# A change to a kernel

A Trainium2 kernel in Tile for eight cores. Each change is traced through the code before it is run; then its result is given, and at the end why.

## The inputs

From the reference program:

~~~python
kernel_name = 'mk_seq_postln_d1_jaxref_r8_a51fd0'
~~~

The reference program's inputs, by name, type and shape, before any split over the cores:

~~~text
L0_attn_x: bfloat16 [4, 1024, 128]
L0_attn_w_aq: bfloat16 [128, 8, 128]
L0_attn_w_ak: bfloat16 [128, 8, 128]
L0_attn_w_av: bfloat16 [128, 8, 128]
L0_attn_w_ao: bfloat16 [8, 128, 128]
L0_ffn_w1_w: bfloat16 [512, 128]
L0_ffn_w1_s: bfloat16 [512]
L0_ffn_w2_w: bfloat16 [512, 128]
L0_ffn_w2_s: bfloat16 [512]
L0_ffn_h1_w: bfloat16 [512, 512]
L0_ffn_h1_s: bfloat16 [512]
L0_ffn_h2_w: bfloat16 [512, 512]
L0_ffn_h2_s: bfloat16 [512]
L0_ffn_w3_w: bfloat16 [128, 512]
L0_ffn_w3_s: bfloat16 [128]
~~~

## The kernel

This version passes the check below. Lines that stand in the diff are not repeated here, as marked.

~~~python
# ... lines 1 to 5 stand in the diff
    PhysicalAddress,
    get_dma_mask_from_physical,
    logical_to_physical_core_id,
)
F32 = mybir.dt.float32
# ... lines 11 to 27 stand in the diff
    ang = freq[:, None] * pos[None, :]
    cos = np.cos(ang)
    sin = np.sin(ang)
    tab = np.zeros((128, 2, 2, 512), np.float64)
    for half in range(2):
        c = cos[:, half * 512 : half * 512 + 512]
        s = sin[:, half * 512 : half * 512 + 512]
        tab[:64, half, 0] = c
        tab[64:, half, 0] = c
        tab[:64, half, 1] = -s
        tab[64:, half, 1] = s
    ident = np.eye(128)
    pair = np.zeros((128, 2, 128))
    for r in range(8):
        for a in range(16):
            pair[r * 16 + a, 0, (r // 2) * 16 + a] = 1
            pair[r * 16 + a, 1, 64 + (r // 2) * 16 + a] = 1
    jj, ii = np.meshgrid(np.arange(128), np.arange(128), indexing="ij")
    mask = np.where(jj > ii, -1e30, 0.0)
# ... lines 47 to 52 stand in the diff
    x = ins["L0_attn_x"]
# ... lines 54 to 78 stand in the diff
        wq = const.tile([128, 512], BF16, name="wq")
# ... lines 80 to 362 stand in the diff
~~~

## The check

Each version is built for the chip and then run in the instruction-level simulator with its race detector on. The run must end, and the outputs must be finite and agree with the reference within bounds. A version can fail by a data race, a semaphore race, a deadlock, NaN or inf, wrong values, a read of memory that it has not written, or a refusal by the build. The simulator fills memory that was never written with NaN and refuses most reads of bytes that still belong to an earlier tile. Tile gives a tile its slot at its first write; tiles of one tag take their slots in the order in which the code first writes them, while other ready work may be reordered; a deadlock over slots is found when the kernel is built. The race detector takes semaphore waits and drains, with what follows from them, as order. Queue order serves between TensorE's matmuls and transposes, except in the row-tile case below; on another engine it does not order a compute instruction's write after an earlier compute instruction's read, whatever the distance. It also counts as data races, when nothing orders them, two engines on one PSUM bank and 32-partition quadrant, reads included; two matmuls from different row tiles of one tiling mode into one bank and quadrant; and two Pool instructions in which different Q7 cores both read or both write the same 16 partitions, the cores being counted from each operand's start partition. A wait on an engine's compute instruction covers its earlier compute instructions. Most reads of SBUF or PSUM bytes last written under another tensor's name are refused, padding included.

## Change 1, to the kernel above

~~~diff
--- before.py
+++ after.py
@@ -1,5 +1,6 @@
 import numpy as np
 import ml_dtypes
+from contextlib import ExitStack
 import concourse.bass as bass
 from concourse import mybir
 from concourse.libnrt import (
@@ -11,17 +12,24 @@
 BF16 = mybir.dt.bfloat16
 ACT = mybir.ActivationFunctionType
 ALU = mybir.AluOpType
+ENG = mybir.EngineType
 NH = 4
 T = 1024
 EPS = 1e-5
+ALL = ("core_a", "core_b", "hbm")
+CHUNKS = {"X": (4, 4), "Y": (2, 2), "Z": (0, 2)}
 def input_shard_spec():
-    return {
+    spec = {
         "L0_attn_x": (("core_a", "core_b"), None, None),
         "L0_attn_w_aq": (None, "hbm", None),
         "L0_attn_w_ak": (None, "hbm", None),
         "L0_attn_w_av": (None, "hbm", None),
         "L0_attn_w_ao": ("hbm", None, None),
     }
+    for n in ("w1", "w2", "h1", "h2", "w3"):
+        spec[f"L0_ffn_{n}_w"] = (ALL, None)
+        spec[f"L0_ffn_{n}_s"] = (ALL,)
+    return spec
 def _tables():
     pos = np.arange(T, dtype=np.float64)
     freq = np.power(10000.0, -np.arange(64, dtype=np.float64) / 64)
@@ -47,6 +55,33 @@
     small = np.concatenate([ident, pair.reshape(128, 256), mask], axis=1)
     bf = ml_dtypes.bfloat16
     return np.ascontiguousarray(tab.reshape(128, 2048)).astype(bf), small.astype(bf)
+def _pack(q0, nq, nheads):
+    pieces = []
+    for h in range(nheads):
+        for J in range(q0 + nq):
+            i0 = max(0, J - q0)
+            pieces.append((h, J, i0, (nq - i0) * 128))
+    banks = []
+    for p in pieces:
+        for b in banks:
+            if b[0] + p[3] <= 512:
+                b[1].append((*p[:3], b[0]))
+                b[0] += p[3]
+                break
+        else:
+            banks.append([p[3], [(*p[:3], 0)]])
+    tiles = []
+    for n in range(0, len(banks), 2):
+        two = sorted(banks[n : n + 2], key=lambda b: -b[0])
+        items, width = [], 0
+        for k, b in enumerate(two):
+            items += [(h, J, i0, k * 512 + o) for h, J, i0, o in b[1]]
+            width = k * 512 + b[0]
+        if len(two) == 2 and two[0][0] < 512:
+            tiles.append(([(h, J, i0, o) for h, J, i0, o in items], width, two[0][0]))
+        else:
+            tiles.append((items, width, 512))
+    return tiles
 def kernel(tc, ins, outs):
     nc = tc.nc
     out = outs[0]
@@ -54,25 +89,33 @@
     tab_np, small_np = _tables()
     tab_d = nc.inline_tensor(tab_np, name="rope_tab")
     small_d = nc.inline_tensor(small_np, name="small_tab")
-    from contextlib import ExitStack
+    V, G = nc.vector, nc.gpsimd
     es = ExitStack()
     with es:
         const = es.enter_context(tc.tile_pool(name="const", bufs=1))
         work = es.enter_context(tc.tile_pool(name="work", bufs=2))
         dram = es.enter_context(tc.tile_pool(name="dram", bufs=1, space=bass.MemoryType.DRAM))
-        psum = es.enter_context(tc.tile_pool(name="psum", bufs=3, space=bass.MemoryType.PSUM))
-        psum_pv = es.enter_context(tc.tile_pool(name="psum_pv", bufs=1, space=bass.MemoryType.PSUM))
-        rx = [const.tile([128, 4, 128], BF16, name=f"rx{g}") for g in range(2)]
-        snd = [const.tile([128, 4, 128], BF16, name=f"snd{g}") for g in range(2)]
-        fin = [const.tile([128, 2, 128], BF16, name=f"fin{g}") for g in range(2)]
-        gat = [dram.tile([4, 512, 128], BF16, name=f"gat{g}") for g in range(2)]
+        ps_s = es.enter_context(tc.tile_pool(name="ps_s", bufs=2, space=bass.MemoryType.PSUM))
+        ps_r = es.enter_context(tc.tile_pool(name="ps_r", bufs=2, space=bass.MemoryType.PSUM))
+        ps_v = es.enter_context(tc.tile_pool(name="ps_v", bufs=1, space=bass.MemoryType.PSUM))
+        rx, snd, fin, gat = {}, {}, {}, {}
+        for c, (q0, nq) in CHUNKS.items():
+            rx[c] = const.tile([128, nq, 128], BF16, name=f"rx{c}")
+            snd[c] = const.tile([128, nq, 128], BF16, name=f"snd{c}")
+            fin[c] = const.tile([128, nq // 2, 128], BF16, name=f"fin{c}")
+            gat[c] = dram.tile([4, nq * 128, 128], BF16, name=f"gat{c}")
+        wmine = const.tile([128, 704], BF16, name="wmine")
+        wall = const.tile([128, 8, 704], BF16, name="wall")
         cc = es.enter_context(
             tc.collective(
                 replica_groups=[list(range(8))],
-                shared_outs=[rx[0][:], rx[1][:], gat[0][:], gat[1][:]],
-                sems=4,
+                shared_outs=[*(t[:] for t in rx.values()), *(t[:] for t in gat.values()), wall[:]],
+                sems=7,
             )
         )
+        sem_rx = dict(zip("XYZ", cc.sems[0:3]))
+        sem_gat = dict(zip("XYZ", cc.sems[3:6]))
+        sem_w = cc.sems[6]
         small = const.tile([128, 512], BF16, name="small")
         tab = const.tile([128, 2, 2, 512], BF16, name="tab")
         xn = const.tile([128, 8, 128], BF16, name="xn")
@@ -80,283 +123,336 @@
         wk = const.tile([128, 512], BF16, name="wk")
         wv = const.tile([128, 512], BF16, name="wv")
         wo = const.tile([128, 4, 128], BF16, name="wo")
+        w12 = const.tile([128, 128], BF16, name="w12")
+        h12 = const.tile([128, 512], BF16, name="h12")
+        w3n = const.tile([16, 512], BF16, name="w3n")
+        s12 = const.tile([128, 1], BF16, name="s12")
+        sh12 = const.tile([128, 1], BF16, name="sh12")
+        s3 = const.tile([16, 1], BF16, name="s3")
         ident = small[:, 0:128]
+        maskT = small[:, 384:512]
         xr = x[0].rearrange("(k p) m -> p k m", p=128)
+        col = lambda n: ins[f"L0_ffn_{n}_s"][:].rearrange("(p o) -> p o", o=1)
+        nc.sync.dma_start(out=xn[:, 0:4], in_=xr[:, 0:4])
         nc.scalar.dma_start(out=small[:], in_=small_d[:])
-        nc.sync.dma_start(out=xn[:], in_=xr)
+        nc.sync.dma_start(out=xn[:, 4:8], in_=xr[:, 4:8])
         nc.scalar.dma_start(out=wk[:], in_=ins["L0_attn_w_ak"][:].rearrange("m h d -> m (h d)"))
-        nc.sync.dma_start(out=wq[:], in_=ins["L0_attn_w_aq"][:].rearrange("m h d -> m (h d)"))
         nc.sync.dma_start(out=tab[:, 0], in_=tab_d[:, 0:1024])
+        nc.scalar.dma_start(out=wq[:], in_=ins["L0_attn_w_aq"][:].rearrange("m h d -> m (h d)"))
         nc.sync.dma_start(out=tab[:, 1], in_=tab_d[:, 1024:2048])
         nc.scalar.dma_start(out=wv[:], in_=ins["L0_attn_w_av"][:].rearrange("m h d -> m (h d)"))
-        nc.scalar.dma_start(out=wo[:], in_=ins["L0_attn_w_ao"][:].rearrange("h d m -> d h m"))
-        wn = {}
-        sc = {}
-        for name, ni in (("w1", 128), ("w2", 128), ("h1", 512), ("h2", 512)):
-            t = const.tile([128, 4, ni], BF16, name=f"{name}n")
-            nc.sync.dma_start(out=t[:], in_=ins[f"L0_ffn_{name}_w"][:].rearrange("(c p) i -> p c i", p=128))
-            s = const.tile([128, 4], BF16, name=f"{name}s")
-            with nc.allow_non_contiguous_dma(reason="small scale vector"):
-                nc.gpsimd.dma_start(out=s[:], in_=ins[f"L0_ffn_{name}_s"][:].rearrange("(c p) -> p c", p=128))
-            wn[name], sc[name] = t, s
-        w3n = const.tile([128, 512], BF16, name="w3n")
+        nc.sync.dma_start(out=wo[:], in_=ins["L0_attn_w_ao"][:].rearrange("h d m -> d h m"))
+        nc.sync.dma_start(out=h12[0:64], in_=ins["L0_ffn_h1_w"][:])
+        nc.sync.dma_start(out=h12[64:128], in_=ins["L0_ffn_h2_w"][:])
+        nc.sync.dma_start(out=w12[0:64], in_=ins["L0_ffn_w1_w"][:])
+        nc.sync.dma_start(out=w12[64:128], in_=ins["L0_ffn_w2_w"][:])
         nc.sync.dma_start(out=w3n[:], in_=ins["L0_ffn_w3_w"][:])
-        w3s = const.tile([128, 1], BF16, name="w3s")
-        with nc.allow_non_contiguous_dma(reason="small scale vector"):
-            nc.gpsimd.dma_start(out=w3s[:], in_=ins["L0_ffn_w3_s"][:].rearrange("(p o) -> p o", o=1))
+        with nc.allow_non_contiguous_dma(reason="small scale vectors"):
+            G.dma_start(out=s12[0:64], in_=col("w1"))
+            G.dma_start(out=s12[64:128], in_=col("w2"))
+            G.dma_start(out=sh12[0:64], in_=col("h1"))
+            G.dma_start(out=sh12[64:128], in_=col("h2"))
+            G.dma_start(out=s3[:], in_=col("w3"))
+        mhalf = const.tile([128, 2, 1], F32, name="mhalf")
+        G.memset(mhalf[:], -0.5)
+        vp = const.tile([128, 8, 4, 130], BF16, name="vp")
+        G.memset(vp[:, :, :, 128:130], 1.0)
         xT = const.tile([128, 1024], BF16, name="xT")
-        for hf in range(2):
-            pt = psum.tile([128, 512], BF16, name="pt", tag="big")
-            for k in range(4):
-                nc.tensor.transpose(pt[:, k * 128 : k * 128 + 128], xn[:, hf * 4 + k, :], ident)
-            nc.vector.tensor_copy(xT[:, hf * 512 : hf * 512 + 512], pt[:])
-        wsw = {}
-        for nm, w in (("k", wk), ("q", wq)):
-            t = const.tile([128, 4, 2, 64], BF16, name=f"wsw{nm}")
-            wv4 = w[:].rearrange("m (h two d) -> m h two d", h=4, two=2)
-            nc.vector.tensor_copy(t[:, :, 0, :], wv4[:, :, 1, :])
-            nc.vector.tensor_copy(t[:, :, 1, :], wv4[:, :, 0, :])
-            wsw[nm] = t
         rot = {
             "q": const.tile([128, 4, 1024], BF16, name="qr"),
             "k": const.tile([128, 4, 1024], BF16, name="kr"),
         }
         wraw = {"q": wq, "k": wk}
-        def rope(kind, h, hf, via_act=False, add=None):
-            pr = psum.tile([128, 2, 512], F32, name="pr", tag="big")
+        wsw = {}
+        wvT = const.tile([128, 512], BF16, name="wvT")
+        wvo = const.tile([128, 512], BF16, name="wvo")
+        def xpose(hf):
+            pt = ps_r.tile([128, 512], BF16, name="pt", tag="r")
+            for k in range(4):
+                nc.tensor.transpose(pt[:, k * 128 : k * 128 + 128], xn[:, hf * 4 + k, :], ident)
+            V.tensor_copy(xT[:, hf * 512 : hf * 512 + 512], pt[:])
+        def swap_halves(kind):
+            t = const.tile([128, 4, 2, 64], BF16, name=f"wsw{kind}")
+            w4 = wraw[kind][:].rearrange("m (h two d) -> m h two d", h=4, two=2)
+            V.tensor_copy(t[:, :, 0, :], w4[:, :, 1, :])
+            V.tensor_copy(t[:, :, 1, :], w4[:, :, 0, :])
+            wsw[kind] = t
+        def rope(kind, h, hf, add=G):
             rhs = xT[:, hf * 512 : hf * 512 + 512]
-            nc.tensor.matmul(pr[:, 0, :], lhsT=wraw[kind][:, h * 128 : h * 128 + 128], rhs=rhs, start=True, stop=True)
-            nc.tensor.matmul(pr[:, 1, :], lhsT=wsw[kind][:, h].rearrange("m a d -> m (a d)"), rhs=rhs, start=True, stop=True)
             tt = work.tile([128, 2, 512], BF16, name="ropet", bufs=3)
-            src = pr
-            if via_act:
-                src = work.tile([128, 2, 512], BF16, name="ropes", bufs=3)
-                nc.scalar.copy(out=src[:], in_=pr[:])
-            nc.vector.tensor_tensor(out=tt[:], in0=src[:], in1=tab[:, hf], op=ALU.mult)
-            (add or nc.gpsimd).tensor_tensor(
-                out=rot[kind][:, h, hf * 512 : hf * 512 + 512], in0=tt[:, 0, :], in1=tt[:, 1, :], op=ALU.add
-            )
-        vp = const.tile([128, 8, 4, 130], BF16, name="vp")
-        nc.gpsimd.memset(vp[:, :, :, 128:130], 1.0)
-        wvo = const.tile([128, 512], BF16, name="wvo")
+            def raw():
+                pr = ps_r.tile([128, 512], F32, name="pr", tag="r")
+                nc.tensor.matmul(pr[:], lhsT=wsw[kind][:, h].rearrange("m a d -> m (a d)"), rhs=rhs, start=True, stop=True)
+                sw = work.tile([128, 512], BF16, name="ropes", bufs=3)
+                nc.scalar.copy(out=sw[:], in_=pr[:])
+                V.tensor_tensor(out=tt[:, 1], in0=sw[:], in1=tab[:, hf, 1], op=ALU.mult)
+            def swp():
+                pr = ps_r.tile([128, 512], F32, name="pr", tag="r")
+                nc.tensor.matmul(pr[:], lhsT=wraw[kind][:, h * 128 : h * 128 + 128], rhs=rhs, start=True, stop=True)
+                V.tensor_tensor(out=tt[:, 0], in0=pr[:], in1=tab[:, hf, 0], op=ALU.mult)
+                add.tensor_tensor(
+                    out=rot[kind][:, h, hf * 512 : hf * 512 + 512], in0=tt[:, 0, :], in1=tt[:, 1, :], op=ALU.add
+                )
+            return [raw, swp]
         def vprep():
-            pt = psum.tile([128, 512], BF16, name="pt", tag="big")
+            pt = ps_r.tile([128, 512], BF16, name="pt", tag="r")
             for h in range(4):
                 nc.tensor.transpose(pt[:, h * 128 : h * 128 + 128], wv[:, h * 128 : h * 128 + 128], ident)
-            wvT = const.tile([128, 512], BF16, name="wvT")
             nc.scalar.copy(out=wvT[:], in_=pt[:])
-            pw = psum.tile([128, 512], F32, name="pw", tag="big")
+        def vprep2():
+            pw = ps_r.tile([128, 512], F32, name="pw", tag="r")
             for h in range(4):
                 nc.tensor.matmul(
                     pw[:, h * 128 : h * 128 + 128], lhsT=wvT[:, h * 128 : h * 128 + 128], rhs=wo[:, h, :], start=True, stop=True
                 )
             nc.scalar.copy(out=wvo[:], in_=pw[:])
-        def vproj(kp):
-            pv_ = psum.tile([128, 2, 512], F32, name="pvp", tag="big")
-            for j in range(2):
-                k = kp * 2 + j
-                nc.tensor.matmul(pv_[:, j, :], lhsT=xT[:, k * 128 : k * 128 + 128], rhs=wvo[:], start=True, stop=True)
-            nc.scalar.copy(
-                out=vp[:, kp * 2 : kp * 2 + 2, :, 0:128],
-                in_=pv_[:].rearrange("p j (h d) -> p j h d", h=4),
+        def vproj(k):
+            def go():
+                pv_ = ps_r.tile([128, 512], F32, name="pvp", tag="r")
+                nc.tensor.matmul(pv_[:], lhsT=xT[:, k * 128 : k * 128 + 128], rhs=wvo[:], start=True, stop=True)
+                nc.scalar.copy(out=vp[:, k, :, 0:128], in_=pv_[:].rearrange("p (h d) -> p h d", h=4))
+            return go
+        def wscale():
+            V.tensor_scalar(out=w12[:], in0=w12[:], scalar1=s12[:], scalar2=None, op0=ALU.mult)
+            V.tensor_scalar(out=h12[:], in0=h12[:], scalar1=sh12[:], scalar2=None, op0=ALU.mult)
+            V.tensor_scalar(out=w3n[:], in0=w3n[:], scalar1=s3[:], scalar2=None, op0=ALU.mult)
+        def wpose():
+            pt = ps_r.tile([128, 704], BF16, name="ptw", tag="r")
+            nc.tensor.transpose(pt[:, 0:128], w12[:], ident)
+            for k in range(4):
+                nc.tensor.transpose(pt[:, 128 + k * 128 : 256 + k * 128], h12[:, k * 128 : k * 128 + 128], ident)
+            for k in range(4):
+                nc.tensor.transpose(pt[:, 640 + k * 16 : 656 + k * 16], w3n[:, k * 128 : k * 128 + 128], small[0:16, 0:16])
+            V.tensor_copy(wmine[:], pt[:])
+            inc = cc.remote_dma_broadcast_einops(wall[:], wmine[:], remote_sem=sem_w, repeat="R p n -> S p R n")
+            cc.wait_inc(sem_w, inc, acquire=[wall[:]])
+        def w_l1(which, c):
+            return wall[:, 2 * c : 2 * c + 2, which * 64 : which * 64 + 64]
+        def w_h(which, k, c):
+            o = 128 + k * 128 + which * 64
+            return wall[:, 2 * c : 2 * c + 2, o : o + 64]
+        def w_o(k):
+            return wall[:, :, 640 + k * 16 : 656 + k * 16]
+        acc = {c: const.tile([128, nq, 128], F32, name=f"acc{c}") for c, (q0, nq) in CHUNKS.items()}
+        def attn(c, heads):
+            q0, nq = CHUNKS[c]
+            tiles = _pack(q0, nq, len(heads))
+            P = work.tile([128, len(tiles) * 1024], BF16, name=f"P{c}", bufs=2)
+            q, k = rot["q"], rot["k"]
+            off = {}
+            spieces = []
+            for n, (items, width, first) in enumerate(tiles):
+                for h, J, i0, o in items:
+                    off[h, J] = (n * 1024 + o, i0)
+                def score(n=n, items=items, width=width, first=first):
+                    ps = ps_s.tile([128, 1024], F32, name="ps", tag="s")
+                    for h, J, i0, o in items:
+                        w = (nq - i0) * 128
+                        diag = J >= q0
+                        nc.tensor.matmul(
+                            ps[:, o : o + w],
+                            lhsT=k[:, heads[h], J * 128 : J * 128 + 128],
+                            rhs=q[:, heads[h], (q0 + i0) * 128 : (q0 + nq) * 128],
+                            start=True,
+                            stop=not diag,
+                        )
+                        if diag:
+                            nc.tensor.matmul(ps[:, o : o + 128], lhsT=ident, rhs=maskT, start=False, stop=True)
+                    if first < 512:
+                        nb = width - 512
+                        assert nb == first
+                        nc.scalar.activation(
+                            out=P[:, n * 1024 : n * 1024 + 1024].rearrange("p (b w) -> p b w", b=2)[:, :, 0:first],
+                            in_=ps[:].rearrange("p (b w) -> p b w", b=2)[:, :, 0:first],
+                            func=ACT.Exp,
+                            scale=1.0 / 128,
+                        )
+                    else:
+                        nc.scalar.activation(
+                            out=P[:, n * 1024 : n * 1024 + width], in_=ps[:, 0:width], func=ACT.Exp, scale=1.0 / 128
+                        )
+                spieces.append(score)
+            st = {}
+            def pvblock(h, i):
+                def go():
+                    if "pv" not in st:
+                        st["pv"] = ps_v.tile([128, 4, 256], F32, name="pv")
+                    s = h * nq + i
+                    last = q0 + i
+                    for J in range(last + 1):
+                        o, i0 = off[h, J]
+                        cc_ = o + (i - i0) * 128
+                        nc.tensor.matmul(
+                            st["pv"][:, s, 0:129],
+                            lhsT=P[:, cc_ : cc_ + 128],
+                            rhs=vp[:, J, heads[h], 0:129],
+                            start=(J == 0),
+                            stop=(J == last),
+                        )
+                    if s == 3:
+                        norm(st["pv"])
+                return go
+            def norm(pv):
+                rinv = work.tile([128, 4, 1], F32, name="rinv")
+                V.reciprocal(rinv[:], pv[:, :, 128:129])
+                tmp = work.tile([128, 4, 128], F32, name="tmp")
+                V.tensor_tensor(out=tmp[:], in0=pv[:, :, 0:128], in1=rinv[:].to_broadcast([128, 4, 128]), op=ALU.mult)
+                for h in range(len(heads)):
+                    t = tmp[:, h * nq : h * nq + nq, :]
+                    if heads[h] == 0:
+                        V.scalar_tensor_tensor(
+                            out=acc[c][:], in0=xn[:, q0 : q0 + nq, :], scalar=0.5, in1=t, op0=ALU.mult, op1=ALU.add
+                        )
+                    elif heads[h] == 3:
+                        V.tensor_tensor(out=snd[c][:], in0=acc[c][:], in1=t, op=ALU.add)
+                    else:
+                        G.tensor_tensor(out=acc[c][:], in0=acc[c][:], in1=t, op=ALU.add)
+            return spieces, [pvblock(h, i) for h in range(len(heads)) for i in range(nq)]
+        def a2a(c):
+            inc = cc.remote_dma_broadcast_einops(
+                rx[c][:], snd[c][:], remote_sem=sem_rx[c], rearrange="R (S a) k m -> S (R a) k m"
             )
-        acc = [const.tile([128, 4, 128], F32, name=f"acc{g}") for g in range(2)]
-        def attn(h, g):
-            nfull = 4 * g
-            P = work.tile([128, nfull * 512 + 1280], BF16, name=f"P{g}", bufs=2)
-            q = rot["q"]
-            k = rot["k"]
-            off = {}
-            base = 0
-            groups = []
-            for j in range(0, nfull, 2):
-                groups.append((base, [(j, 0, 0), (j + 1, 0, 512)]))
-                base += 1024
-            groups.append((base, [(nfull, 0, 0), (nfull + 3, 3, 512), (nfull + 1, 1, 640)]))
-            groups.append((base + 1024, [(nfull + 2, 2, 0)]))
-            for b0, items in groups:
-                ps = psum.tile([128, 1024], F32, name="ps", tag="big")
-                n = 0
-                for J, i0, o in items:
-                    w = 512 - i0 * 128
-                    nc.tensor.matmul(
-                        ps[:, o : o + w],
-                        lhsT=k[:, h, J * 128 : J * 128 + 128],
-                        rhs=q[:, h, g * 512 + i0 * 128 : g * 512 + 512],
-                        start=True,
-                        stop=(J < nfull),
-                    )
-                    if J >= nfull:
-                        nc.tensor.matmul(ps[:, o : o + 128], lhsT=ident, rhs=small[:, 384:512], start=False, stop=True)
-                    off[J] = (b0 + o, i0)
-                    n = max(n, o + w)
-                nc.scalar.activation(out=P[:, b0 : b0 + n], in_=ps[:, 0:n], func=ACT.Exp, scale=1.0 / 128)
-            pv = psum_pv.tile([128, 4, 256], F32, name="pv")
-            for i in range(4):
-                for J in range(nfull + i + 1):
-                    o, i0 = off[J]
-                    c = o + (i - i0) * 128
-                    nc.tensor.matmul(
-                        pv[:, i, 0:129], lhsT=P[:, c : c + 128], rhs=vp[:, J, h, 0:129], start=(J == 0), stop=(J == nfull + i)
-                    )
-            rinv = work.tile([128, 4, 1], F32, name="rinv")
-            nc.vector.reciprocal(rinv[:], pv[:, :, 128:129])
-            tmp = work.tile([128, 4, 128], F32, name="tmp")
-            nc.vector.tensor_tensor(out=tmp[:], in0=pv[:, :, 0:128], in1=rinv[:].to_broadcast([128, 4, 128]), op=ALU.mult)
-            if h == 0:
-                nc.vector.scalar_tensor_tensor(
-                    out=acc[g][:], in0=xn[:, g * 4 : g * 4 + 4, :], scalar=0.5, in1=tmp[:], op0=ALU.mult, op1=ALU.add
-                )
-            else:
-                dst = snd[g] if h == 3 else acc[g]
-                nc.gpsimd.tensor_tensor(out=dst[:], in0=acc[g][:], in1=tmp[:], op=ALU.add)
-        wT = {}
-        def ffn_weights():
-            for name in ("w1", "w2", "h1", "h2"):
-                ni = 128 if name[0] == "w" else 512
-                nk = ni // 128
-                t = const.tile([128, nk, 512], BF16, name=f"{name}T")
-                sw = work.tile([128, 4, 512], BF16, name="sw")
-                for c in range(4):
-                    nc.vector.tensor_scalar(
-                        out=sw[:, c, 0:ni], in0=wn[name][:, c, :], scalar1=sc[name][:, c : c + 1], scalar2=None, op0=ALU.mult
-                    )
-                for kk in range(nk):
-                    pt = psum.tile([128, 512], BF16, name="pt", tag="big")
-                    for c in range(4):
-                        nc.tensor.transpose(pt[:, c * 128 : c * 128 + 128], sw[:, c, kk * 128 : kk * 128 + 128], ident)
-                    nc.vector.tensor_copy(t[:, kk, :], pt[:])
-                wT[name] = t
-            s3 = work.tile([128, 512], BF16, name="s3", bufs=1)
-            nc.vector.tensor_scalar(out=s3[:], in0=w3n[:], scalar1=w3s[:], scalar2=None, op0=ALU.mult)
-            t = const.tile([128, 4, 128], BF16, name="w3T")
-            pt = psum.tile([128, 512], BF16, name="pt", tag="big")
-            for c in range(4):
-                nc.tensor.transpose(pt[:, c * 128 : c * 128 + 128], s3[:, c * 128 : c * 128 + 128], ident)
-            nc.vector.tensor_copy(t[:].rearrange("p c m -> p (c m)"), pt[:])
-            wT["w3"] = t
-        def layernorm(src, dst):
+            cc.wait_inc(sem_rx[c], inc, acquire=[rx[c][:]])
+        def layernorm(src, dst, nt):
             st = work.tile([128, 2, 6], F32, name="st")
             mv = work.tile([128, 2, 2], F32, name="mv")
-            for t in range(2):
-                nc.vector.bn_stats(out=st[:, t, :], in_=src[:, t, :])
-                nc.vector.bn_aggr(out=mv[:, t, :], in_=st[:, t, :])
+            for t in range(nt):
+                V.bn_stats(out=st[:, t, :], in_=src[:, t, :])
+                V.bn_aggr(out=mv[:, t, :], in_=st[:, t, :])
             ve = work.tile([128, 2, 1], F32, name="ve")
-            nc.vector.tensor_scalar(out=ve[:], in0=mv[:, :, 1:2], scalar1=EPS, scalar2=None, op0=ALU.add)
+            V.tensor_scalar(out=ve[:, 0:nt], in0=mv[:, 0:nt, 1:2], scalar1=EPS, scalar2=None, op0=ALU.add)
             rstd = work.tile([128, 2, 1], F32, name="rstd")
-            nc.gpsimd.tensor_tensor(out=rstd[:], in0=ve[:], in1=mhalf[:], op=ALU.pow)
-            for t in range(2):
-                nc.vector.tensor_scalar(
+            G.tensor_tensor(out=rstd[:, 0:nt], in0=ve[:, 0:nt], in1=mhalf[:, 0:nt], op=ALU.pow)
+            for t in range(nt):
+                V.tensor_scalar(
                     out=dst[:, t, :], in0=src[:, t, :], scalar1=mv[:, t, 0:1], scalar2=rstd[:, t, :], op0=ALU.subtract, op1=ALU.mult
                 )
-        mhalf = const.tile([128, 2, 1], F32, name="mhalf")
-        nc.gpsimd.memset(mhalf[:], -0.5)
-        def a2a(g):
-            inc = cc.remote_dma_broadcast_einops(
-                rx[g][:], snd[g][:], remote_sem=cc.sems[g], rearrange="R (S a) k m -> S (R a) k m"
-            )
-            cc.wait_inc(cc.sems[g], inc, acquire=[rx[g][:]])
-        def ffn(g):
-            p1 = psum.tile([128, 2, 128], F32, name="p1", tag="big")
-            rv = rx[g][:].rearrange("p (t o) m -> p t o m", o=2)
-            for o in range(2):
-                nc.tensor.matmul(p1[:], lhsT=small[:, 128 + o * 128 : 256 + o * 128], rhs=rv[:, :, o, :], start=(o == 0), stop=(o == 1))
-            y = work.tile([128, 2, 128], BF16, name="y")
-            layernorm(p1, y)
-            pt = psum.tile([128, 256], BF16, name="pt", tag="big")
-            for t in range(2):
-                nc.tensor.transpose(pt[:, t * 128 : t * 128 + 128], y[:, t, :], ident)
-            yT = work.tile([128, 256], BF16, name="yT")
-            nc.vector.tensor_copy(yT[:], pt[:])
-            pa = psum.tile([128, 4, 256], F32, name="pa", tag="big")
-            pb = psum.tile([128, 4, 256], F32, name="pb", tag="big")
-            for c in range(4):
-                nc.tensor.matmul(pa[:, c, :], lhsT=wT["w1"][:, 0, c * 128 : c * 128 + 128], rhs=yT[:], start=True, stop=True)
-            for c in range(4):
-                nc.tensor.matmul(pb[:, c, :], lhsT=wT["w2"][:, 0, c * 128 : c * 128 + 128], rhs=yT[:], start=True, stop=True)
-            sl = work.tile([128, 4, 256], BF16, name="sl")
-            nc.scalar.activation(out=sl[:], in_=pa[:], func=ACT.Silu)
-            h0 = work.tile([128, 4, 256], BF16, name="h0")
-            nc.vector.tensor_tensor(out=h0[:], in0=pb[:], in1=sl[:], op=ALU.mult)
-            hcur = h0
-            for name in ("h1", "h2"):
-                ph = psum.tile([128, 4, 256], F32, name="ph", tag="big")
-                for c in range(4):
-                    for kk in range(4):
+        def ffn(c):
+            q0, nq = CHUNKS[c]
+            nt = nq // 2
+            N = nt * 128
+            S = {}
+            def f_in():
+                p1 = ps_r.tile([128, nt, 128], F32, name="p1", tag="r")
+                rv = rx[c][:].rearrange("p (t o) m -> p t o m", o=2)
+                for o in range(2):
+                    nc.tensor.matmul(
+                        p1[:], lhsT=small[:, 128 + o * 128 : 256 + o * 128], rhs=rv[:, :, o, :], start=(o == 0), stop=(o == 1)
+                    )
+                S["y"] = work.tile([128, nt, 128], BF16, name=f"y{c}")
+                layernorm(p1, S["y"], nt)
+            def f_l1():
+                pt = ps_r.tile([128, N], BF16, name="pt", tag="r")
+                for t in range(nt):
+                    nc.tensor.transpose(pt[:, t * 128 : t * 128 + 128], S["y"][:, t, :], ident)
+                yT = work.tile([128, N], BF16, name=f"yT{c}")
+                V.tensor_copy(yT[:], pt[:])
+                pa = ps_s.tile([128, 4, N], F32, name="pa", tag="s")
+                pb = ps_s.tile([128, 4, N], F32, name="pb", tag="s")
+                for k in range(4):
+                    nc.tensor.matmul(pa[:, k, :], lhsT=w_l1(0, k), rhs=yT[:], start=True, stop=True)
+                for k in range(4):
+                    nc.tensor.matmul(pb[:, k, :], lhsT=w_l1(1, k), rhs=yT[:], start=True, stop=True)
+                sl = work.tile([128, 4, N], BF16, name=f"sl{c}")
+                nc.scalar.activation(out=sl[:], in_=pa[:], func=ACT.Silu)
+                S["h"] = work.tile([128, 4, N], BF16, name=f"h0{c}")
+                V.tensor_tensor(out=S["h"][:], in0=pb[:], in1=sl[:], op=ALU.mult)
+            def f_h(which):
+                def go():
+                    ph = ps_s.tile([128, 4, N], F32, name="ph", tag="s")
+                    for o in range(4):
+                        for k in range(4):
+                            nc.tensor.matmul(
+                                ph[:, o, :], lhsT=w_h(which, k, o), rhs=S["h"][:, k, :], start=(k == 0), stop=(k == 3)
+                            )
+                    S["h"] = work.tile([128, 4, N], BF16, name=f"h{which + 1}{c}")
+                    nc.scalar.activation(out=S["h"][:], in_=ph[:], func=ACT.Gelu)
+                return go
+            def f_out():
+                po = ps_r.tile([128, nt, 128], F32, name="po", tag="r")
+                for t in range(nt):
+                    for k in range(4):
                         nc.tensor.matmul(
-                            ph[:, c, :], lhsT=wT[name][:, kk, c * 128 : c * 128 + 128], rhs=hcur[:, kk, :], start=(kk == 0), stop=(kk == 3)
-                        )
-                hn = work.tile([128, 4, 256], BF16, name=f"hn{name}")
-                nc.scalar.activation(out=hn[:], in_=ph[:], func=ACT.Gelu)
-                hcur = hn
-            po = psum.tile([128, 2, 128], F32, name="po", tag="big")
-            for t in range(2):
-                for kk in range(4):
-                    nc.tensor.matmul(
-                        po[:, t, :], lhsT=hcur[:, kk, t * 128 : t * 128 + 128], rhs=wT["w3"][:, kk, :], start=(kk == 0), stop=(kk == 3)
-                    )
-            z = work.tile([128, 2, 128], F32, name="z")
-            nc.vector.tensor_tensor(out=z[:], in0=po[:], in1=y[:], op=ALU.add)
-            layernorm(z, fin[g])
-        def gather(g):
-            sem = cc.sems[2 + g]
-            for arm in tc.SwitchCoreId([mybir.EngineType.Pool, mybir.EngineType.SP]):
+                            po[:, t, :], lhsT=S["h"][:, k, t * 128 : t * 128 + 128], rhs=w_o(k), start=(k == 0), stop=(k == 3)
+                        )
+                z = work.tile([128, nt, 128], F32, name=f"z{c}")
+                V.tensor_tensor(out=z[:], in0=po[:], in1=S["y"][:], op=ALU.add)
+                layernorm(z, fin[c], nt)
+                gather(c)
+            return [f_in, f_l1, f_h(0), f_h(1), f_out]
+        def gather(c):
+            q0, nq = CHUNKS[c]
+            nt = nq // 2
+            sem = sem_gat[c]
+            for arm in tc.SwitchCoreId([ENG.Pool, ENG.SP]):
                 r = arm.logical % 8
                 dst_phys = logical_to_physical_core_id(arm.logical - r, arm.node_id_4, trn_type="TRN2")
                 pa = PhysicalAddress.from_phys(dst_phys, node_id=arm.node_id_4)
                 mask = get_dma_mask_from_physical(arm.pa.phys, dst_phys)
-                masks.add(bin(mask).count("1"))
-                dv = gat[g][:].rearrange("b (t o c a) m -> c o b a t m", t=2, o=2, c=8, a=16)[r]
+                dv = gat[c][:].rearrange("b (t o c a) m -> c o b a t m", t=nt, o=2, c=8, a=16)[r]
                 cc.remote_dma(
-                    dv,
-                    fin[g][:],
-                    remote_sem=sem,
-                    pid=pa.pnc,
-                    routing_id=pa.rid,
-                    dma_engine_mask=mask,
+                    dv, fin[c][:], remote_sem=sem, pid=pa.pnc, routing_id=pa.rid, dma_engine_mask=mask
                 )
                 if r == 0:
                     total = 0
                     for rr in range(8):
                         sp = logical_to_physical_core_id(arm.logical + rr, arm.node_id_4, trn_type="TRN2")
                         total += bin(get_dma_mask_from_physical(sp, dst_phys)).count("1")
-                    cc.wait_inc(sem, total, acquire=[gat[g][:]])
-                    ov = out[:, g * 512 : g * 512 + 512, :].rearrange("b (s r) m -> s b (r m)", s=16)
-                    iv = gat[g][:].rearrange("b (s r) m -> s b (r m)", s=16)
+                    cc.wait_inc(sem, total, acquire=[gat[c][:]])
+                    ov = out[:, q0 * 128 : (q0 + nq) * 128, :].rearrange("b (s r) m -> s b (r m)", s=16)
+                    iv = gat[c][:].rearrange("b (s r) m -> s b (r m)", s=16)
                     nc.sync.dma_start(out=ov, in_=iv)
-        masks = set()
-        V, G = nc.vector, nc.gpsimd
-        rope("k", 0, 0, False, V)
-        rope("k", 0, 1, True, G)
-        rope("q", 0, 1, False, V)
-        vprep()
-        rope("k", 1, 0, True, G)
-        vproj(0)
-        vproj(1)
-        rope("k", 1, 1, False, G)
-        rope("q", 1, 1, True, G)
-        vproj(2)
-        vproj(3)
-        attn(0, 1)
-        rope("k", 2, 0, False, G)
-        rope("k", 2, 1, True, G)
-        rope("q", 2, 1, False, G)
-        attn(1, 1)
-        rope("k", 3, 0, True, G)
-        rope("k", 3, 1, False, G)
-        rope("q", 3, 1, False, G)
-        attn(2, 1)
-        rope("q", 0, 0, False, G)
-        rope("q", 1, 0, False, G)
-        ffn_weights()
-        attn(3, 1)
-        a2a(1)
-        rope("q", 2, 0, False, G)
-        rope("q", 3, 0, False, G)
-        for h in range(4):
-            attn(h, 0)
-        a2a(0)
-        ffn(1)
-        gather(1)
-        ffn(0)
-        gather(0)
+        def mix(main, *fillers):
+            fill = [f for fs in fillers for f in fs]
+            n = len(main)
+            done = 0
+            for i, m in enumerate(main):
+                m()
+                want = (len(fill) * (i + 1)) // n
+                while done < want:
+                    fill[done]()
+                    done += 1
+        def rot3(h):
+            return rope("k", h, 0) + rope("k", h, 1) + rope("q", h, 1)
+        with tc.manual_schedule(engines={ENG.PE}):
+            xpose(0)
+            xpose(1)
+            swap_halves("k")
+            swap_halves("q")
+            for f in rope("k", 0, 0, V) + rope("k", 0, 1) + rope("q", 0, 1, V):
+                f()
+            vprep()
+            r1 = rot3(1)
+            r1[0]()
+            r1[1]()
+            vprep2()
+            s0, p0 = attn("X", [0])
+            mix(s0, [vproj(0), vproj(1), *r1[2:4], vproj(2), vproj(3), *r1[4:6], vproj(4), vproj(5), vproj(6), vproj(7)])
+            s1, p1 = attn("X", [1])
+            r2 = rot3(2)
+            mix([s1[0], s1[1], p0[0], s1[2], p0[1], s1[3], p0[2], p0[3]], r2)
+            s2, p2 = attn("X", [2])
+            r3 = rot3(3)
+            wscale()
+            mix([s2[0], s2[1], p1[0], s2[2], p1[1], s2[3], p1[2], p1[3]], r3, [wpose])
+            s3_, p3 = attn("X", [3])
+            r4 = rope("q", 0, 0) + rope("q", 1, 0) + rope("q", 2, 0)
+            mix([s3_[0], s3_[1], p2[0], s3_[2], p2[1], s3_[3], p2[2], p2[3]], r4)
+            r5 = rope("q", 3, 0)
+            sy0, py0 = attn("Y", [0, 1])
+            sy1, py1 = attn("Y", [2, 3])
+            sz0, pz0 = attn("Z", [0, 1])
+            sz1, pz1 = attn("Z", [2, 3])
+            mix([sy0[0], p3[0], sy0[1], p3[1], p3[2], p3[3]], r5)
+            a2a("X")
+            mix([sy1[0], *py0[0:2], sy1[1], *py0[2:4]])
+            mix([sz0[0], *py1[0:2], sz1[0], *py1[2:4]])
+            a2a("Y")
+            mix([*pz0, *pz1])
+            a2a("Z")
+        fx, fy, fz = ffn("X"), ffn("Y"), ffn("Z")
+        for n in range(5):
+            fx[n]()
+            fy[n]()
+        for n in range(5):
+            fz[n]()
~~~

### Trace

1. Hunks in order.
 - Imports, `ENG`, `ALL`, `CHUNKS`: three query chunks, X (4,4), Y (2,2), Z (0,2).
 - `input_shard_spec`: FFN weights and scales are split over all eight cores.
 - `_pack`: places score pieces in PSUM banks.
 - Pools: `ps_s` 2 bufs, `ps_r` 2, `ps_v` 1. Per-chunk `rx/snd/fin/gat`, new `wmine`, `wall`, 7 semaphores.
 - Loads: `w12`, `h12`, `w3n` and their scales in partition pieces.
 - `rope`, `vproj` become closures. `wscale/wpose` broadcast the weights.
 - `attn`, `norm`, `a2a`, `ffn`, `gather` go per chunk. `mix` interleaves, with TensorE in a manual schedule.

2. Shards. 512 rows over eight cores give 64, and w3's 128 rows give 16. These match `w12[0:64]`, `w12[64:128]` and `w3n` of 16 partitions. Does the shard order equal the rank order R of `wall`? The `pair` table takes rank r to batch `r // 2`, and x is split over (core_a, core_b) with the heads over hbm. So rank is (core_a, core_b, hbm), the order of `ALL`. It agrees.

3. `_pack` for X: J=0..4 are 512 wide, J=5 is 384, J=6 is 256, J=7 is 128. Banks are five full, one 384+128, one 256: seven banks, four tiles, so `s0[3]` exists. The last tile has width 256. For Y with two heads, the pieces 256,256,256,128 twice give banks 512,512,512,256: two tiles, widths 1024 and 768. For Z, pieces 256,128 twice give banks 512 and 256: one tile of width 768. Could the exp read unwritten columns? The first bank is 512 wide in every two-bank tile, so 0:width is all written. The `first < 512` branch is never taken.

4. Score accumulation. The mask matmul with `start=False` follows its `start=True` matmul at once, on bits just set. A later piece's `start=True` in the same bank clears bits only, as the Trainium skill's PSUM page states, and the earlier piece is already complete. In PV, slots 0 and 1 share a bank, but each `pvblock` finishes its J loop before the next begins. For X i=0, J runs 0..4 and i0 is 0 throughout. For i=3, J=7 has i0=3, so its column is `o + 0`. For Z i=0 only J=0 is taken. The indices hold.

5. PSUM space: `ps_s` 2 x 4096 B is 4 banks, `ps_r` 2 x 2048 B is 2, `ps_v` 4096 B is 2, total 8. `ptw` takes 704 x 2 = 1408 B, within a bank. X's `pa` is 4 x 256 x 4 = 4096 B and each 256-column group stays inside a bank.

6. Slot cycles under the fixed TensorE order. P of X has 2 slots: `s2[0]` needs P of head 0 free, and `p0[3]` has been issued in the preceding mix. `s3_[0]` needs P of head 1, whose `p1[3]` is in the mix before. `pv` has one slot: `p1[0]` waits for `norm` of head 0, which depends only on `p0`. `sy0` writes PY, a different tag from p3's P. Y and Z each use two P tiles for two slots. `ropet` has 3 slots and its pieces are issued in tile order. In `f_l1`, pa and pb need both `s` slots; X's pair is released by Silu and the multiply before Y's pair. No cycle is formed.

7. Is everything written before its read? `s0` needs k head 0 in both halves and q head 0 upper: three ropes before it. Its mix has 4 mains and 12 fillers, so all eight vproj and the rest of head 1 are issued before `p0[0]`. r2 fills head 2 before `s2[0]`; r3 head 3 before `s3_[0]`. Y heads 0,1 need q lower halves from r4; heads 2,3 need q2 from r4 and q3 from r5, mixed with `sy0` before `sy1[0]`. The closures named raw and swp have swapped names, but the `wsw` product meets `tab[:, hf, 1]` (sine) and the `wraw` product meets the cosine. The values are right.

8. `norm`: head 0 seeds `acc[c]` from xn and t, heads 1 and 2 add on Pool, head 3 writes `snd`. For Y, heads 0 and 1 come from one tmp, slices `h*2 : h*2+2`, in slot order `s = h*nq + i`. GpSimd operands are all SBUF.

9. `wpose`: w12 goes to columns 0:128, h12 block k to 128+128k, w3 to 640+16k, the last at 688:704. The w3 transposes use 16 rows with a 16 x 16 identity. Do they form a row-tile conflict with the full transposes in the bank? All four sit at row tile 0 and the others use the whole array, so they are not different row tiles of one mode. Outputs are disjoint, unit-step, even-length and start on 4-byte boundaries, so 2-byte pairs land where addressed, by the Trainium skill's PSUM page. Every column of `wmine` is written.

10. Weight reads. `w_h(which, k, o)` takes ranks 2o and 2o+1, 64 rows each: 128 outputs in natural order. `w_l1` likewise. The operand is a 3-D AP [128,2,64] with a 128-element count, and `w_o` as rhs is [128,8,16] against a 2-D output of 128 columns. Strides over SBUF in the free dims are legal for the engine. Whether the builder insists on equal ranks is not printed; the element counts agree.

11. Semaphores: three for rx, three for gat, one for wall, each with one wait. `wall` and each `rx` are written once and acquired through `wait_inc`, so no increment of another round can meet a wait. A core sends X, then Y, then Z without needing core 0's gather, so the waits form no ring. The `gat` waits count eight senders, as the code's loop does.

12. Gather for Y: 256 = 1*2*8*16, dv is (o b a t m), and `fin` partition is o*64 + b*16 + a from `pair`. It matches. Output rows are 512:1024, 256:512 and 0:256, covering 1024. In `layernorm` with nt=1 only slices 0:nt are read, and each is written.

13. In-place `wscale` reads and writes identical addresses with bf16 scalars, legal on VectorE. `mhalf` and the ones in `vp` come before their readers. SBUF growth is small: wall 11264 B, and two PX tiles 16384 B where the two P1 tiles before took 13312 B.

14. Weighing: no ordering, slot or index fault emerged. The riskiest new access is the read of `wall` in the FFN, closed by `cc.wait_inc(sem_w, inc, acquire=[wall[:]])`. The residual risk is the builder's view of the 3-D weight operands. The forecast is that the version passes.

Verdict before the run: it passes the check (chance of passing: 77 in 100).

### Result

The version was refused by the build.

~~~text
AssertionError: matmul: the stationary operand (lhsT) lowers to [[5632, 128], [704, 2], [1, 64]], which must be a [K, M] pattern with exactly one free dimension (got 3 dims including the partition dim); slice or rearrange lhsT so its free dims merge (the compiler back end: "RHS AP can only have one free dimension")
~~~

## Trying a fix

The message says that a stationary operand has two free dimensions, `[704, 2]` and `[1, 64]`, beside the partition step 5632. In `wall`, a tile of [128, 8, 704], 8 x 704 is 5632, and neighbouring ranks lie 704 elements apart. `w_l1` and `w_h` take ranks 2c and 2c+1 with 64 columns of each, so the halves cannot merge into one run of 128. The change passes them as `lhsT` in `f_l1` and `f_h`; step 10 accepted this on element counts. A repair can supply each 128 x 128 weight block as one run. A local reorder after the broadcast does so and keeps the rank shards and the send. `w_o` has the same split layout; as `rhs` it is not named by the message, but its [8, 16] shape against a 128-column output is mended too.

~~~diff
--- before.py
+++ after.py
@@ -107,4 +107,5 @@
         wmine = const.tile([128, 704], BF16, name="wmine")
         wall = const.tile([128, 8, 704], BF16, name="wall")
+        wf = const.tile([128, 5632], BF16, name="wf")
         cc = es.enter_context(
             tc.collective(
@@ -227,11 +228,22 @@
             inc = cc.remote_dma_broadcast_einops(wall[:], wmine[:], remote_sem=sem_w, repeat="R p n -> S p R n")
             cc.wait_inc(sem_w, inc, acquire=[wall[:]])
+        def wflat():
+            for b in range(10):
+                V.tensor_copy(
+                    wf[:, b * 512 : b * 512 + 512].rearrange("p (r d) -> p r d", r=8), wall[:, :, b * 64 : b * 64 + 64]
+                )
+            for k in range(4):
+                o = 5120 + k * 128
+                V.tensor_copy(
+                    wf[:, o : o + 128].rearrange("p (r d) -> p r d", r=8), wall[:, :, 640 + k * 16 : 656 + k * 16]
+                )
         def w_l1(which, c):
-            return wall[:, 2 * c : 2 * c + 2, which * 64 : which * 64 + 64]
+            o = which * 512 + c * 128
+            return wf[:, o : o + 128]
         def w_h(which, k, c):
-            o = 128 + k * 128 + which * 64
-            return wall[:, 2 * c : 2 * c + 2, o : o + 64]
+            o = (2 + 2 * k + which) * 512 + c * 128
+            return wf[:, o : o + 128]
         def w_o(k):
-            return wall[:, :, 640 + k * 16 : 656 + k * 16]
+            return wf[:, 5120 + k * 128 : 5248 + k * 128]
         acc = {c: const.tile([128, nq, 128], F32, name=f"acc{c}") for c, (q0, nq) in CHUNKS.items()}
         def attn(c, heads):
@@ -451,4 +463,5 @@
             mix([*pz0, *pz1])
             a2a("Z")
+        wflat()
         fx, fy, fz = ffn("X"), ffn("Y"), ffn("Z")
         for n in range(5):
~~~

Every FFN weight operand becomes one run of 128 elements. Ten blocks of 512 and four of 128 fill all 5632 columns, in the old rank order, and the copies read `wall` behind its acquire. The new tile costs 11264 bytes per partition, which should fit. The build had stopped at the first FFN matmul, so the gelu layers, the per-chunk gathers and the slot scheduling remain untested; a fault hidden there is the main risk. Chance of passing: 73 in 100.

The patched version passed the check.

The run confirms that one-run operands cure the refusal; the patched version was not run on a chip. "The build had stopped at the first FFN matmul" is inexact: the `p1` matmul in `f_in` is traced earlier, and its `lhsT` slices `small`. No run tested the `w_o` copies alone, so their need is unproven. The patch keeps the broadcast but adds a second 11264-byte buffer and fourteen VectorE copies between `wall` and its readers.

## Why change 1 failed

The builder's rule decides the case: outside DoubleRow a stationary operand may have only one free dimension, so two dims pass only where they merge; with the inner step of 1 here, the outer step would have to equal the inner run. Sharding by rank broke this by putting the rest of a rank's columns between neighbouring halves. Before the change each core transposed the whole weights itself, and `lhsT=wT["w1"][:, 0, c * 128 : c * 128 + 128]` was one unbroken run.

On a chip. The build refuses this version, so no program exists and nothing reaches a chip.

The trace in hindsight. Step 10 had the fault in hand. It wrote the operand as "a 3-D AP [128,2,64] with a 128-element count" and then said "Strides over SBUF in the free dims are legal for the engine". It left the builder's view open, and step 14 named that as the residual risk yet forecast a pass. Neither step computed the rank step or asked whether the two dims merge for a stationary operand.

The printed code hinted at the rule. In `rope` the other multi-dimensional `lhsT` is flattened by `wsw[kind][:, h].rearrange("m a d -> m (a d)")`, whereas `rv[:, :, o, :]` stands unflattened as `rhs`.

Step 6 is loose, though not on this fault: the calls of the `ffn` closures stand after the `with tc.manual_schedule(engines={ENG.PE})` block, so its heading of a fixed TensorE order does not extend to `f_l1`.

To carry over. When a change makes a matmul's `lhsT` a slice across a dimension of a packed buffer, compute the steps of its free dims and check that they merge into one; a matching element count does not show it.
